# A change to a kernel

A Trainium2 kernel in raw Bass. Each change is traced through the code before it is run; then its result is given, and at the end why.

## The reference

~~~python
import numpy as np
import jax
import jax.numpy as jnp
def _softmax(x, axis=-1):
    return jax.nn.softmax(x, axis=axis)
def _gelu(x):
    return jax.nn.gelu(x, approximate=True)
def _silu(x):
    return jax.nn.silu(x)
def _sigmoid(x):
    return jax.nn.sigmoid(x)
def _layernorm(x, axis=-1, eps=1e-05):
    m = jnp.mean(x, axis=axis, keepdims=True)
    v = jnp.var(x, axis=axis, keepdims=True)
    return (x - m) / jnp.sqrt(v + eps)
def _scatter_add(tgt, idx, src, axis=0):
    return tgt.at[idx].add(src)
def _segment_sum(src, seg, n):
    return jax.ops.segment_sum(src, seg, n)
kernel_name = 'mk_adj_preln_d1_adj_r2_e39c36'
def setup_inputs(seed: int=0):
    np.random.seed(seed)
    _w = jnp.asarray
    def _rec_inputs():
        import jax
        import jax.numpy as jnp
        _gk = jax.random.key(seed)
        x = -0.0005207 + 1.001 * jax.random.normal(jax.random.fold_in(_gk, 1), (4096, 128), jnp.float32)
        _w = (1.0 + jnp.arange(4096, dtype=jnp.float32)) ** (-0.5)
        _w = _w / _w.mean()
        _pij = jnp.clip(0.00390625 * _w[:, None] * _w[None, :], 0.0, 1.0)
        _a = jax.random.uniform(jax.random.fold_in(_gk, 2), (4096, 4096)) < _pij
        adj = _a.astype(jnp.int32)
        return (x, adj)
    x, adj = _rec_inputs()
    def _L0_gnn_setup():
        import jax, jax.numpy as jnp
        import numpy as np
        ALPHA = 0.2
        NEG_INF = -9000000000000000.0
        key = jax.random.key(seed)
        k1, k2, k3, k4 = jax.random.split(key, 4)
        N, F_in, F_out = (4096, 128, 128)
        x = jax.random.normal(k1, (N, F_in), dtype=jnp.float32)
        adj = jax.random.randint(k2, (N, N), 0, 2, dtype=jnp.int32)
        W = jax.random.normal(k3, (F_in, F_out), dtype=jnp.float32) * (1.0 / np.sqrt(F_in))
        a = jax.random.normal(k4, (2 * F_out, 1), dtype=jnp.float32) * 0.05
        return {'x': x, 'adj': adj, 'W': W, 'a': a}
    _L0_gnn_all = _L0_gnn_setup()
    _L0_gnn_in = {k: v for k, v in _L0_gnn_all.items() if k in ('W', 'a')}
    del _L0_gnn_all
    return {'x': x, 'adj': adj, 'L0_gnn_W': _L0_gnn_in['W'], 'L0_gnn_a': _L0_gnn_in['a']}
def reference(x, adj, L0_gnn_W, L0_gnn_a):
    import jax
    import jax.numpy as jnp
    def _L0_gnn_ref(x, adj, W, a):
        import jax, jax.numpy as jnp
        import numpy as np
        ALPHA = 0.2
        NEG_INF = -9000000000000000.0
        h = x @ W
        F_out = h.shape[1]
        a1 = a[:F_out, 0]
        a2 = a[F_out:, 0]
        s1 = h @ a1
        s2 = h @ a2
        e = jax.nn.leaky_relu(s1[:, None] + s2[None, :], negative_slope=ALPHA)
        scores = jnp.where(adj > 0, e, NEG_INF)
        attention = jax.nn.softmax(scores, axis=1)
        h_prime = attention @ h
        return jax.nn.elu(h_prime)
    h = jnp.maximum(_layernorm(x, axis=-1), 0.0)
    x = x + _L0_gnn_ref(h, adj, L0_gnn_W, L0_gnn_a)
    return x
_drawn_inputs = setup_inputs
def setup_inputs(seed=0):
    import zlib
    import numpy as np
    out = dict(_drawn_inputs(seed))
    spreads = {}
    factors = {}
    for name, (base, spread) in spreads.items():
        noise = np.random.default_rng([zlib.crc32(name.encode()), seed]).standard_normal(out[name].shape)
        drawn = base * np.exp(spread * noise) if base else spread * noise
        out[name] = jnp.asarray(drawn.astype(out[name].dtype))
    for name, factor in factors.items():
        out[name] = (out[name] * factor).astype(out[name].dtype)
    return out
~~~

## The kernel

This version passes the check below.

~~~python
import concourse.bass as bass
from concourse import mybir
from contextlib import ExitStack
def gat_kernel(nc: bass.Bass, x: bass.AP, adj: bass.AP, adjT: bass.AP, W: bass.AP, wT: bass.AP, a: bass.AP,
               out: bass.AP):
    import math
    fp32 = mybir.dt.float32
    fp16 = mybir.dt.float16
    bf16 = mybir.dt.bfloat16
    i32 = mybir.dt.int32
    ALU = mybir.AluOpType
    ACT = mybir.ActivationFunctionType
    AX = mybir.AxisListType
    P = 128
    N, F = x.shape
    T = N // P
    GT = 4
    G = T // GT
    CHUNK = (1, 1, 2, 2, 2)
    C = len(CHUNK)
    UNITS = ((0, 1), (1, 2), (2, 4), (4, 6), (6, 7), (7, 8))
    ST = 8
    S = T // ST
    SC = ST * P
    SH = SC // 2
    HB = ST // 2
    QB = ST // 4
    R = 16
    WR = 8
    XN = 4
    D = F + 1
    S1, NS2, H0, H1 = 0, 1, 2, F + 2
    HC = F + 2
    HW = F + 3
    EPS = 1e-5
    SLOPE = 0.2
    NEG = -9000000000000000.0
    LOGTOP = 11 * math.log(2.0)
    LOGSCALE = 10 * math.log(2.0)
    TRUNC = 1.0 - 2.0 ** -11
    FP16_TOP = 65000.0
    GB = 2
    GB0 = 4
    LOW_AT = 4
    LAST = 4
    LAST0 = 2
    WARM = 30
    WARM_TURN = (6, 14, 10)
    AHEAD = 8
    COPY_AT, ELU_AT, ADD_AT, OUT_AT = 5, (9, 11, 13, 15), 2, 20
    TINY = 2.0 ** -76
    MEAN = 2.0 ** -4
    TINY_BLOCK = T - LAST - 1
    SMAX = 3.75
    BITS = 2 * SC * 0.25 + 0.5
    RUNNING = math.log(2.0)
    NORM2_MAX, NORM2_MIN = 7.5, 2.0 ** -8
    x_v = x.rearrange("(p t) f -> p t f", p=P)
    out_v = out.rearrange("(p t) f -> p t f", p=P)
    adj_v = adj.rearrange("(p t) n -> t p n", p=P)
    ctx = ExitStack()
    with ctx:
        def sb(name, shape, dt=fp32):
            return ctx.enter_context(nc.sbuf_tensor(name, shape, dt))
        def sem(name):
            return ctx.enter_context(nc.semaphore(name))
        xs = sb("xs", [P, T, F])
        xm = sb("xm", [P, ST, F])
        ww = sb("ww", [P, HC])
        wT_sb = sb("wT_sb", [P, F])
        a_sb = sb("a_sb", [P, 2])
        ident = sb("ident", [P, P])
        bst = sb("bst", [P, T, 6])
        mv = sb("mv", [P, T, 2])
        logv = sb("logv", [P, T])
        rstd = sb("rstd", [P, T])
        shift = sb("shift", [P, T])
        ysum = sb("ysum", [P, G + 1])
        square = sb("square", [P, P])
        mean_rows = sb("mean_rows", [P, D], fp16)
        tiny = sb("tiny", [P, P], bf16)
        hs = sb("hs", [P, T, HW])
        norm2 = sb("norm2", [P, 1])
        low = sb("low", [P, 1])
        runmin = sb("runmin", [P, 1])
        bias_v = sb("bias_v", [P, 1])
        ext = sb("ext", [P, 3])
        viol = sb("viol", [P, 7])
        flag = sb("flag", [P, 1], i32)
        cqf = sb("cqf", [P, T, 2])
        cqp = sb("cqp", [P, T, 2])
        vf = sb("vf", [P, T])
        cp = sb("cp", [P, N])
        gs = sb("gs", [P, T, 2 * D], fp16)
        ring = sb("ring", [P, R, SC], i32)
        junk = sb("junk", [P, 2, 2, SC], bf16)
        bits = sb("bits", [P, S * T // 2])
        w = sb("w", [P, WR, SC])
        xn = w[:, WR - 3:WR - 1, :].rearrange("p b (g k f) -> p (b g) k f", g=2, k=GT)
        yT = w[:, WR - 1, :].rearrange("p (g n) -> p g n", g=2)
        acc = sb("acc", [P, ST, D])
        rt = sb("rt", [P, ST])
        res = sb("res", [P, ST, F])
        en = sb("en", [P, ST, F])
        c_rows = en[0:T - ST, 0, :]
        scratch = nc.dram_tensor("c_scratch", [T - ST, P], fp32)
        row_adj = ring[:, 0:4, :].rearrange("p k n -> p (k n)")
        scores = w[:, 0:4, :].rearrange("p b n -> p (b n)")
        penalty = ring[:, 4:8, :].rearrange("p k n -> p (k n)").bitcast(fp32)
        scores_t = scores.rearrange("p (q t) -> p t q", t=T)
        s2_bc = cp[:, :]
        s2_bc_t = cp[:, :].rearrange("p (q t) -> p t q", t=T)
        late = w[:, WR - 1, :]
        probs_T = late[:, 0:GT * P]
        g_hp = late[:, 512:512 + F]
        g_en = late[:, 512 + F:512 + 2 * F]
        g_res = late[:, 512 + 2 * F:512 + 3 * F]
        g_cols = late[:, 512 + 3 * F:512 + 3 * F + 4]
        neg_max, den = g_cols[:, 0:1], g_cols[:, 1:2]
        ps = ctx.enter_context(nc.psum_tensor("ps", [P, 8, 512], fp32))
        cqp16 = cqp[:, :, :].bitcast(fp16).rearrange("p t (c h) -> p t c h", h=2)
        w16 = [w[:, k, :].bitcast(fp16).rearrange("p (n h) -> p n h", h=2) for k in range(WR)]
        x_in = [sem(f"x_in{c}") for c in range(C)]
        a_in = sem("a_in")
        w_in = sem("w_in")
        adj_in = [sem(f"adj_in{k}") for k in range(R)]
        out_done = sem("out_done")
        last_out = sem("last_out")
        ident_zero = sem("ident_zero")
        ident_ready = sem("ident_ready")
        consts_ready = sem("consts_ready")
        wa_mm = sem("wa_mm")
        ww_ready = sem("ww_ready")
        norm_ready = sem("norm_ready")
        stats_step = sem("stats_step")
        var_ready = sem("var_ready")
        log_ready = sem("log_ready")
        rstd_ready = sem("rstd_ready")
        shift_ready = sem("shift_ready")
        xn_pool = sem("xn_pool")
        xn_dve = sem("xn_dve")
        xT_ready = sem("xT_ready")
        yT_ready = sem("yT_ready")
        h_mm = sem("h_mm")
        h_act = sem("h_act")
        ysum_ready = sem("ysum_ready")
        mean_mm = sem("mean_mm")
        mean_hi = sem("mean_hi")
        mean_ready = sem("mean_ready")
        low_ready = sem("low_ready")
        low_turned = sem("low_turned")
        bias_ready = sem("bias_ready")
        dve_step = sem("dve_step")
        viol_ready = sem("viol_ready")
        viol_turned = sem("viol_turned")
        flag_ready = sem("flag_ready")
        cq_exp = sem("cq_exp")
        cq_hi = sem("cq_hi")
        cq_ready = sem("cq_ready")
        v_ready = sem("v_ready")
        c_turned = sem("c_turned")
        c_copied = sem("c_copied")
        rows_turned = sem("rows_turned")
        rows_ready = sem("rows_ready")
        rows_out = sem("rows_out")
        c_in = sem("c_in")
        g_hi = sem("g_hi")
        g_lo = sem("g_lo")
        bits_ready = sem("bits_ready")
        w_ready = sem("w_ready")
        w_half = sem("w_half")
        w_used = sem("w_used")
        acc_done = sem("acc_done")
        hi_copied = sem("hi_copied")
        acc_ready = sem("acc_ready")
        rt_ready = sem("rt_ready")
        exp_ready = sem("exp_ready")
        relu_ready = sem("relu_ready")
        elu_ready = sem("elu_ready")
        en_free = sem("en_free")
        acc_free = sem("acc_free")
        xm_ready = sem("xm_ready")
        last_relu = sem("last_relu")
        relu_x = sem("relu_x")
        last_res = sem("last_res")
        gen_col = sem("gen_col")
        gen_row = sem("gen_row")
        gen_s2 = sem("gen_s2")
        gen_adj = sem("gen_adj")
        gen_step = sem("gen_step")
        gen_scores = sem("gen_scores")
        gen_probs = sem("gen_probs")
        gen_turned = sem("gen_turned")
        gen_copied = sem("gen_copied")
        gen_num = sem("gen_num")
        gen_min = sem("gen_min")
        gen_exp = sem("gen_exp")
        gen_res = sem("gen_res")
        gen_out = sem("gen_out")
        DVE_TILES = [1, 1, 1, 1, 1, 1, 1, 3]
        RUN_GROUPS = 3
        EARLY_BANKS, LATE_BANKS = (0, 1, 6, 7), ((2, 3), (4, 5))
        block = ctx.enter_context(nc.Block())
        def unit_of(g):
            return [a <= g < b for a, b in UNITS].index(True)
        def h_tiles(g):
            v = ps[:, 2 + 2 * (g % 2):4 + 2 * (g % 2), 0:2 * HC].rearrange("p b (k c) -> p b k c", k=2)
            return hs[:, g * GT:(g + 1) * GT, 0:HC].rearrange("p (b k) c -> p b k c", k=2), v
        def chosen(eng):
            eng.wait_ge(flag_ready, 1)
            return eng.value_load(flag[0:1, 0:1], min_val=0, max_val=1)
        @block.sync
        def _(sp):
            at = 0
            for c in range(C):
                b = slice(at * GT, (at + CHUNK[c]) * GT)
                sp.dma_start(xs[:, b, :], x_v[:, b, :]).then_inc(x_in[c], 16)
                at += CHUNK[c]
            for n in range(S * T):
                if n >= R:
                    sp.wait_ge(w_ready, n - R + 1)
                    sp.wait_ge(bits_ready, (n - R) // 2 + 1)
                sp.dma_start(ring[:, n % R, :], adjT[n]).then_inc(adj_in[n % R], 16)
            for half in range(2):
                sp.wait_ge(last_res, 2 * half + 2)
                t = (S - 1) * ST + half * HB
                sp.dma_start(out_v[:, t:t + HB, :], res[:, half * HB:(half + 1) * HB, :]).then_inc(last_out, 16)
            general = chosen(sp)
            sp.wait_ge(last_out, 32)
            with sp.If(general == 1):
                sp.wait_ge(w_ready, S * T)
                sp.wait_ge(bits_ready, S * T // 2)
                sp.dma_start(row_adj, adj_v[0]).then_inc(gen_adj, 16)
                with sp.Fori(1, T) as t:
                    sp.wait_ge(gen_scores, t)
                    sp.dma_start(row_adj, adj_v[t]).then_inc(gen_adj, 16)
        @block.gpsimd
        def _(pool):
            nc.gpsimd.memset(ident[:, :], 0.0).then_inc(ident_zero, 1)
            pool.wait_ge(ident_zero, 1)
            nc.gpsimd.affine_select(out=ident[:, :], in_=ident[:, :], compare_op=ALU.not_equal, fill=1.0,
                                    base=0, pattern=[[-1, P]], channel_multiplier=1).then_inc(ident_ready, 1)
            nc.gpsimd.memset(mean_rows[:, F:D], N * MEAN / 2)
            nc.gpsimd.memset(tiny[:, :], TINY / 64)
            nc.gpsimd.memset(hs[:, :, H1:HW], 1.0).then_inc(consts_ready, 1)
            nc.gpsimd.memset(acc[:, :, F], 1.0).then_inc(acc_free, 1)
            for g in range(G):
                pool.wait_ge(shift_ready, unit_of(g) + 1)
                if g >= XN:
                    pool.wait_ge(xT_ready, g - XN + 1)
                for k in range(GT - DVE_TILES[g]):
                    t = g * GT + k
                    last = nc.gpsimd.tensor_scalar(xn[:, g % XN, k, :], xs[:, t, :], rstd[:, t:t + 1],
                                                   shift[:, t:t + 1], ALU.mult, ALU.add)
                last.then_inc(xn_pool, 1)
            pool.wait_ge(rows_ready, 1)
            pool.dma_start(scratch[:, :], c_rows).then_inc(rows_out, 16)
            pool.wait_ge(rows_out, 16)
            pool.dma_start(cp[:, SC:N], scratch[:, :].rearrange("t q -> (t q)").partition_broadcast(P)).then_inc(c_in, 16)
            with pool.Fori(0, S - 1) as s:
                pool.wait_ge(elu_ready, s + 1)
                nc.gpsimd.tensor_tensor(res[:, :, :], en[:, :, :], xs[:, bass.ds(s * ST, ST), :],
                                        ALU.add).then_inc(en_free, 1)
                pool.wait_ge(en_free, s + 1)
                pool.dma_start(out_v[:, bass.ds((s + 1) * ST - ST, ST), :], res[:, :, :]).then_inc(out_done, 16)
                pool.wait_ge(out_done, s * 16 + 16)
            pool.wait_ge(xm_ready, 1)
            for k in range(4):
                b = slice(k * QB, (k + 1) * QB)
                pool.wait_ge(last_relu, k + 1)
                nc.gpsimd.tensor_tensor(res[:, b, :], res[:, b, :], xm[:, b, :], ALU.add).then_inc(relu_x, 1)
            general = chosen(pool)
            with pool.If(general == 1):
                pool.wait_ge(last_out, 32)
                with pool.Fori(0, T) as t:
                    pool.wait_ge(gen_res, t + 1)
                    pool.dma_start(out_v[:, bass.ds(t, 1), :], g_res.unsqueeze(1)).then_inc(gen_out, 16)
                pool.wait_ge(gen_out, 16 * T)
        @block.tensor
        def _(pe):
            def turn(g):
                pe.wait_ge(xn_pool, g + 1)
                pe.wait_ge(xn_dve, g + 1)
                if g >= 2:
                    pe.wait_ge(yT_ready, g - 1)
                for k in range(GT):
                    last = nc.tensor.transpose(ps[:, g % 2, k * P:(k + 1) * P], xn[:, g % XN, k, :], ident[:, :])
                last.then_inc(xT_ready, 1)
            def c_wide(n):
                for k in range(GT):
                    last = nc.tensor.transpose(ps[:, 6 + n, k * P:(k + 1) * P],
                                               cqp[:, n * GT + k, 0:1].to_broadcast([P, P]), ident[:, :])
                last.then_inc(c_turned, 1)
            pe.wait_ge(ident_ready, 1)
            for k in range(WARM):
                nc.tensor.transpose(ps[:, 7, 0:P], ident[:, :], ident[:, :])
            def keep_warm(n):
                for _ in range(n):
                    nc.tensor.matmul(ps[:, 6, 0:P], tiny[:, :], tiny[:, :], start=True, stop=True)
            pe.wait_ge(w_in, 32)
            pe.wait_ge(a_in, 16)
            nc.tensor.matmul(ps[:, 7, 0:2], wT_sb[:, :], a_sb[:, :], start=True, stop=True).then_inc(wa_mm, 1)
            pe.wait_ge(consts_ready, 1)
            keep_warm(WARM_TURN[0])
            turn(0)
            keep_warm(WARM_TURN[1])
            pe.wait_ge(ww_ready, 1)
            for g in range(G):
                if g + 1 < G:
                    turn(g + 1)
                pe.wait_ge(yT_ready, g + 1)
                if g >= 2:
                    pe.wait_ge(h_act, g - 1)
                if g == LOW_AT + 2:
                    pe.wait_ge(bias_ready, 1)
                for k in range(GT):
                    last = nc.tensor.matmul(ps[:, 2 + 2 * (g % 2) + k // 2, (k % 2) * HC:(k % 2 + 1) * HC],
                                            yT[:, g % 2, k * P:(k + 1) * P], ww[:, :], start=True, stop=True)
                last.then_inc(h_mm, 1)
                if g == 1:
                    keep_warm(WARM_TURN[2])
                if g == 2:
                    pe.wait_ge(cq_ready, 1)
                    c_wide(0)
                    c_wide(1)
                if g == LOW_AT:
                    pe.wait_ge(low_ready, 1)
                    nc.tensor.transpose(ps[:, 3 + 2 * (LOW_AT % 2), 512 - P:512], low[:, :].to_broadcast([P, P]),
                                        ident[:, :]).then_inc(low_turned, 1)
            def products(s, first, jb, banks, ends=False):
                if banks[0] == 0:
                    if first:
                        pe.wait_ge(g_lo, jb + 1)
                    if first and jb == TINY_BLOCK:
                        pe.wait_ge(mean_ready, 1)
                    if jb == T - 1:
                        pe.wait_ge(w_half, s + 1)
                    else:
                        pe.wait_ge(w_ready, s * T + (jb + 1))
                if banks[0] == HB and jb == T - 1:
                    pe.wait_ge(w_ready, s * T + T)
                for i in banks:
                    hi = w16[jb % WR][:, i * P:(i + 1) * P, 1]
                    lo = w16[jb % WR][:, i * P:(i + 1) * P, 0]
                    nc.tensor.matmul(ps[:, i, 0:2 * D], hi, gs[:, jb, :], start=(jb == 0), stop=False)
                    if jb == TINY_BLOCK:
                        nc.tensor.matmul(ps[:, i, 0:D], tiny[:, :], mean_rows[:, :], start=False, stop=False)
                    last = nc.tensor.matmul(ps[:, i, 0:D], lo, gs[:, jb, 0:D], start=False, stop=(jb == T - 1))
                if jb == T - 1:
                    last.then_inc(acc_done, 1)
                elif ends:
                    last.then_inc(w_used, 1)
            def quarters(s, first):
                for quarter in range(4):
                    for jb in range(T - (LAST0 if first else LAST), T):
                        products(s, first, jb, range(quarter * QB, (quarter + 1) * QB), quarter == 3)
            pe.wait_ge(c_copied, 2)
            pe.wait_ge(yT_ready, G)
            for jb in range(GB0):
                products(0, True, jb, EARLY_BANKS)
            pe.wait_ge(h_act, G)
            pe.wait_ge(ysum_ready, 1)
            nc.tensor.matmul(ps[:, 4, 0:F], square[:, :], ww[:, H0:H1], start=True, stop=True).then_inc(mean_mm, 1)
            pe.wait_ge(cq_ready, 2)
            nc.tensor.transpose(ps[0:T - ST, 5, 0:P], cqp[:, ST:T, 0], ident[:, :]).then_inc(rows_turned, 1)
            for jb in range(GB0):
                products(0, True, jb, LATE_BANKS[0])
            pe.wait_ge(mean_ready, 1)
            pe.wait_ge(rows_ready, 1)
            for jb in range(GB0):
                products(0, True, jb, LATE_BANKS[1], True)
            for jb in range(GB0, T - LAST0, GB):
                for half in range(2):
                    for k in range(GB):
                        products(0, True, jb + k, range(half * HB, (half + 1) * HB), half == 1)
            quarters(0, True)
            with pe.Fori(1, S) as s:
                for jb in range(0, T - LAST, GB):
                    for half in range(2):
                        if jb == 0:
                            pe.wait_ge(acc_ready, (s - 1) * 2 + (half + 1))
                        for k in range(GB):
                            products(s, False, jb + k, range(half * HB, (half + 1) * HB), half == 1)
                quarters(s, False)
            pe.wait_ge(viol_ready, 1)
            pe.wait_ge(acc_ready, (S - 1) * 2 + 1)
            nc.tensor.transpose(ps[0:1, 0, 0:P], viol[:, 0:1], ident[:, :]).then_inc(viol_turned, 1)
            general = chosen(pe)
            with pe.If(general == 1):
                pe.wait_ge(acc_ready, (S - 1) * 2 + 4)
                pe.wait_ge(exp_ready, S - 1 + 4)
                with pe.Fori(0, T) as t:
                    pe.wait_ge(gen_col, t + 1)
                    nc.tensor.matmul(ps[:, 0, 0:P], square[:, :], ident[:, :], start=True, stop=True).then_inc(gen_row, 1)
                with pe.Fori(0, T) as t:
                    pe.wait_ge(gen_probs, t + 1)
                    for g in range(G):
                        for k in range(GT):
                            last = nc.tensor.transpose(ps[:, 0, k * P:(k + 1) * P], scores_t[:, g * GT + k, :],
                                                       ident[:, :])
                        last.then_inc(gen_turned, 1)
                        pe.wait_ge(gen_copied, t * G + (g + 1))
                        for k in range(GT):
                            j = g * GT + k
                            last = nc.tensor.matmul(ps[:, 1, 0:F], probs_T[:, k * P:(k + 1) * P], hs[:, j, H0:H1],
                                                    start=(j == 0), stop=(j == T - 1))
                    last.then_inc(gen_num, 1)
        @block.scalar
        def _(act):
            nc.scalar.preload_act_table_set("natural_log_exp_and_others")
            act.dma_start(a_sb[:, :], a).then_inc(a_in, 16)
            act.dma_start(wT_sb[:, :], wT).then_inc(w_in, 16)
            act.dma_start(ww[:, H0:H1], W).then_inc(w_in, 16)
            def deviations(u):
                act.wait_ge(var_ready, u + 1)
                b = slice(UNITS[u][0] * GT, UNITS[u][1] * GT)
                nc.scalar.activation(logv[:, b], mv[:, b, 1], ACT.Ln, bias=EPS).then_inc(log_ready, 1)
                act.wait_ge(log_ready, u + 1)
                nc.scalar.activation(rstd[:, b], logv[:, b], ACT.Exp, scale=-0.5).then_inc(rstd_ready, 1)
            def rectify(g):
                act.wait_ge(xT_ready, g + 1)
                if g >= 2:
                    act.wait_ge(h_mm, g - 1)
                nc.scalar.activation(yT[:, g % 2, :], ps[:, g % 2, :], ACT.Relu,
                                     accum_out=ysum[:, g:g + 1]).then_inc(yT_ready, 1)
            def read_h(g):
                act.wait_ge(h_mm, g + 1)
                to, of = h_tiles(g)
                nc.scalar.copy(to, of).then_inc(h_act, 1)
            def factors(b):
                nc.scalar.activation(cqf[:, b, :], hs[:, b, S1:NS2 + 1], ACT.Exp, bias=LOGTOP,
                                     scale=1.0 - SLOPE).then_inc(cq_exp, 1)
            def g_high(t):
                act.wait_ge(v_ready, 1 if t < RUN_GROUPS * GT else 2)
                nc.scalar.activation(gs[:, t, 0:D], hs[:, t, H0:HW], ACT.Copy, scale=vf[:, t:t + 1]).then_inc(g_hi, 1)
            def test_bits(s, pair, first):
                for k in (2 * pair, 2 * pair + 1):
                    act.wait_ge(adj_in[k % R], 16 * (s * (T // R) + (k // R + 1)))
                if not (first and pair < 2):
                    act.wait_ge(bits_ready, s * (T // 2) + (pair - 1))
                k = 2 * pair % R
                nc.scalar.activation(junk[:, pair % 2, :, :], ring[:, k:k + 2, :], ACT.Square, bias=-0.5,
                                     accum_out=bits[:, bass.ds(s * (T // 2) + pair, 1)]).then_inc(bits_ready, 1)
            deviations(0)
            deviations(1)
            rectify(0)
            deviations(2)
            rectify(1)
            read_h(0)
            deviations(3)
            read_h(1)
            act.wait_ge(h_act, 2)
            factors(slice(0, ST))
            rectify(2)
            deviations(4)
            rectify(3)
            read_h(2)
            deviations(5)
            rectify(4)
            rectify(5)
            read_h(3)
            rectify(6)
            rectify(7)
            act.wait_ge(bias_ready, 1)
            nc.scalar.activation(vf[:, 0:RUN_GROUPS * GT], hs[:, 0:RUN_GROUPS * GT, NS2], ACT.Exp, bias=bias_v[:, :],
                                 scale=-1.0).then_inc(v_ready, 1)
            act.wait_ge(consts_ready, 1)
            g_high(0)
            read_h(4)
            g_high(1)
            read_h(5)
            g_high(2)
            read_h(6)
            g_high(3)
            read_h(7)
            act.wait_ge(h_act, G)
            factors(slice(ST, T))
            nc.scalar.activation(vf[:, RUN_GROUPS * GT:T], hs[:, RUN_GROUPS * GT:T, NS2], ACT.Exp, bias=bias_v[:, :],
                                 scale=-1.0).then_inc(v_ready, 1)
            g_high(4)
            act.wait_ge(mean_mm, 1)
            nc.scalar.mul(mean_rows[:, 0:F], ps[:, 4, 0:F], MEAN).then_inc(mean_hi, 1)
            act.wait_ge(rows_turned, 1)
            nc.scalar.copy(c_rows, ps[0:T - ST, 5, 0:P]).then_inc(rows_ready, 1)
            for t in range(GB0 + 1, AHEAD):
                g_high(t)
            def copy_high(s):
                act.wait_ge(acc_free, s + 1)
                for half in range(2):
                    act.wait_ge(acc_done, s * 4 + (2 * half + 2))
                    b = half * HB
                    nc.scalar.copy(acc[:, b:b + HB, :], ps[:, b:b + HB, 0:D]).then_inc(hi_copied, 1)
            def elu_part(s, part):
                if part == 0:
                    act.wait_ge(rt_ready, s + 1)
                    act.wait_ge(en_free, s)
                if part == 2:
                    act.wait_ge(exp_ready, s + 1)
                for b in range((part % 2) * HB, (part % 2 + 1) * HB):
                    if part < 2:
                        last = nc.scalar.activation(en[:, b, :], acc[:, b, 0:F], ACT.Exp, scale=rt[:, b:b + 1])
                    else:
                        last = nc.scalar.activation(acc[:, b, 0:F], acc[:, b, 0:F], ACT.Relu, scale=rt[:, b:b + 1])
                if part == 1:
                    last.then_inc(exp_ready, 1)
                if part == 3:
                    last.then_inc(relu_ready, 1)
            def rounds(s, first):
                for jb in range(T):
                    if jb % 2 == 1:
                        test_bits(s, jb // 2, first)
                    if first and jb + AHEAD < T:
                        g_high(jb + AHEAD)
                    if jb == COPY_AT and not first:
                        copy_high(s - 1)
                    if not first and jb in ELU_AT:
                        elu_part(s - 1, ELU_AT.index(jb))
            rounds(0, True)
            with act.Fori(1, S) as s:
                rounds(s, False)
            act.wait_ge(w_in, 32)
            act.wait_ge(mean_mm, 1)
            nc.scalar.activation(square[:, :], wT_sb[:, :], ACT.Square, accum_out=norm2[:, :]).then_inc(norm_ready, 1)
            nc.scalar.activation(xm[:, :, :], xs[:, (S - 1) * ST:T, :], ACT.Identity, bias=-1.0).then_inc(xm_ready, 1)
            act.wait_ge(acc_free, S)
            act.wait_ge(en_free, S - 1)
            for k in range(4 + 1):
                if k < 4:
                    b = slice(k * QB, (k + 1) * QB)
                    act.wait_ge(acc_done, (S - 1) * 4 + k + 1)
                    nc.scalar.copy(acc[:, b, :], ps[:, b, 0:D]).then_inc(hi_copied, 1)
                if k >= 1:
                    act.wait_ge(rt_ready, (S - 1) + k)
                    for b in range((k - 1) * QB, k * QB):
                        last = nc.scalar.activation(en[:, b, :], acc[:, b, 0:F], ACT.Exp, scale=rt[:, b:b + 1])
                    last.then_inc(exp_ready, 1)
            general = chosen(act)
            with act.If(general == 1):
                with act.Fori(0, T) as t:
                    act.wait_ge(gen_scores, t + 1)
                    nc.scalar.activation(scores, scores, ACT.Exp, bias=neg_max, accum_out=den).then_inc(gen_probs, 1)
                    for g in range(G):
                        act.wait_ge(gen_turned, t * G + (g + 1))
                        nc.scalar.copy(probs_T, ps[:, 0, :]).then_inc(gen_copied, 1)
                    act.wait_ge(gen_min, t + 1)
                    nc.scalar.activation(g_en, g_en, ACT.Exp).then_inc(gen_exp, 1)
        @block.vector
        def _(dve):
            steps = [0]
            def step(ins):
                steps[0] += 1
                ins.then_inc(dve_step, 1)
                dve.wait_ge(dve_step, steps[0])
            first_of = [sum(CHUNK[:c]) for c in range(C)]
            def moments(g):
                if g in first_of:
                    dve.wait_ge(x_in[first_of.index(g)], 16)
                for t in range(g * GT, (g + 1) * GT):
                    nc.vector.bn_stats(bst[:, t, :], xs[:, t, :]).then_inc(stats_step, 1)
            def aggregate(u):
                dve.wait_ge(stats_step, UNITS[u][1] * GT)
                for t in range(UNITS[u][0] * GT, UNITS[u][1] * GT):
                    last = nc.vector.bn_aggr(mv[:, t, :], bst[:, t, :])
                last.then_inc(var_ready, 1)
            def shifts(u):
                b = slice(UNITS[u][0] * GT, UNITS[u][1] * GT)
                dve.wait_ge(rstd_ready, u + 1)
                nc.vector.scalar_tensor_tensor(shift[:, b], mv[:, b, 0], -1.0, rstd[:, b], ALU.mult,
                                               ALU.mult).then_inc(shift_ready, 1)
            def normalise(g):
                dve.wait_ge(rstd_ready, unit_of(g) + 1)
                if g >= XN:
                    dve.wait_ge(xT_ready, g - XN + 1)
                for k in range(GT - DVE_TILES[g], GT):
                    t = g * GT + k
                    last = nc.vector.tensor_scalar(xn[:, g % XN, k, :], xs[:, t, :], mv[:, t, 0:1],
                                                   rstd[:, t:t + 1], ALU.subtract, ALU.mult)
                last.then_inc(xn_dve, 1)
            def c_copy(n):
                dve.wait_ge(c_turned, n + 1)
                nc.vector.tensor_copy(cp[:, n * SH:(n + 1) * SH], ps[:, 6 + n, :]).then_inc(c_copied, 1)
            def split(n, b):
                dve.wait_ge(cq_exp, n)
                nc.vector.tensor_scalar(cqp16[:, b, :, 1], cqf[:, b, :], FP16_TOP, TRUNC, ALU.min,
                                        ALU.mult).then_inc(cq_hi, 1)
                dve.wait_ge(cq_hi, n)
                nc.vector.scalar_tensor_tensor(cqp16[:, b, :, 0], cqf[:, b, :], FP16_TOP, cqp16[:, b, :, 1], ALU.min,
                                               ALU.subtract).then_inc(cq_ready, 1)
            moments(0)
            aggregate(0)
            moments(1)
            shifts(0)
            normalise(0)
            aggregate(1)
            moments(2)
            dve.wait_ge(wa_mm, 1)
            nc.vector.tensor_copy(ww[:, S1:S1 + 1], ps[:, 7, 0:1])
            nc.vector.tensor_scalar(ww[:, NS2:NS2 + 1], ps[:, 7, 1:2], -1.0, None, ALU.mult).then_inc(ww_ready, 1)
            shifts(1)
            normalise(1)
            moments(3)
            aggregate(2)
            moments(4)
            shifts(2)
            normalise(2)
            moments(5)
            normalise(3)
            aggregate(3)
            moments(6)
            shifts(3)
            normalise(4)
            aggregate(4)
            split(1, slice(0, ST))
            moments(7)
            shifts(4)
            normalise(5)
            aggregate(5)
            normalise(6)
            shifts(5)
            normalise(G - 1)
            dve.wait_ge(h_act, RUN_GROUPS)
            nc.vector.tensor_reduce(low[:, :], hs[:, 0:RUN_GROUPS * GT, NS2], AX.X, ALU.min).then_inc(low_ready, 1)
            c_copy(0)
            c_copy(1)
            dve.wait_ge(low_turned, 1)
            step(nc.vector.tensor_reduce(runmin[:, :], ps[:, 3 + 2 * (LOW_AT % 2), 512 - P:512], AX.X, ALU.min))
            nc.vector.tensor_scalar(bias_v[:, :], runmin[:, :], LOGSCALE, None, ALU.add).then_inc(bias_ready, 1)
            def weights(s, jb, first):
                if first and jb == 0:
                    dve.wait_ge(c_copied, 2)
                if first and jb == WR - 3:
                    dve.wait_ge(xT_ready, G)
                if first and jb == WR - 1:
                    dve.wait_ge(h_mm, G)
                if not first and jb == 0:
                    dve.wait_ge(c_in, 16)
                dve.wait_ge(adj_in[jb % R], 16 * (s * (T // R) + (jb // R + 1)))
                if jb >= WR:
                    dve.wait_ge(w_used, s * (T - 1) + (jb - WR + 1))
                elif not first and jb < WR - 1:
                    dve.wait_ge(w_used, (s - 1) * (T - 1) + (T - WR + jb + 1))
                elif not first:
                    dve.wait_ge(acc_done, s * 4)
                if jb == T - 1:
                    nc.vector.scalar_tensor_tensor(
                        w[:, jb % WR, 0:SH], cp[:, bass.ds(s * SC, SH)], cqp[:, jb, 1:2],
                        ring[:, jb % R, 0:SH], ALU.max, ALU.mult).then_inc(w_half, 1)
                    nc.vector.scalar_tensor_tensor(
                        w[:, jb % WR, SH:SC], cp[:, bass.ds(s * SC + SH, SH)], cqp[:, jb, 1:2],
                        ring[:, jb % R, SH:SC], ALU.max, ALU.mult).then_inc(w_ready, 1)
                else:
                    nc.vector.scalar_tensor_tensor(
                        w[:, jb % WR, :], cp[:, bass.ds(s * SC, SC)], cqp[:, jb, 1:2],
                        ring[:, jb % R, :], ALU.max, ALU.mult).then_inc(w_ready, 1)
            def g_low(t):
                dve.wait_ge(g_hi, t + 1)
                nc.vector.scalar_tensor_tensor(gs[:, t, D:2 * D], hs[:, t, H0:HW], vf[:, t:t + 1], gs[:, t, 0:D],
                                               ALU.mult, ALU.subtract).then_inc(g_lo, 1)
            weights(0, 0, True)
            weights(0, 1, True)
            g_low(0)
            g_low(1)
            weights(0, 2, True)
            g_low(2)
            dve.wait_ge(yT_ready, G)
            step(nc.vector.reduce_sum(ysum[:, G:G + 1], ysum[:, 0:G], AX.X))
            nc.vector.tensor_copy(square[:, :], ysum[:, G:G + 1].to_broadcast([P, P])).then_inc(ysum_ready, 1)
            weights(0, 3, True)
            g_low(3)
            split(2, slice(ST, T))
            dve.wait_ge(mean_hi, 1)
            nc.vector.scalar_tensor_tensor(mean_rows[64:P, 0:F], ps[64:P, 4, 0:F], MEAN, mean_rows[64:P, 0:F],
                                           ALU.mult, ALU.subtract).then_inc(mean_ready, 1)
            for jb in range(GB0, T):
                weights(0, jb, True)
                g_low(jb)
            def add_low(s):
                for half in range(2):
                    dve.wait_ge(hi_copied, s * 2 + (half + 1))
                    b = slice(half * HB, (half + 1) * HB)
                    nc.vector.tensor_tensor(acc[:, b, :], acc[:, b, :], ps[:, b, D:2 * D], ALU.add).then_inc(acc_ready, 1)
            with dve.Fori(1, S) as s:
                for jb in range(T):
                    weights(s, jb, False)
                    if jb == ADD_AT:
                        add_low(s - 1)
                    if jb == ADD_AT + 1:
                        dve.wait_ge(acc_ready, s * 2)
                        nc.vector.reciprocal(rt[:, :], acc[:, :, F]).then_inc(rt_ready, 1)
                    if jb == OUT_AT:
                        dve.wait_ge(relu_ready, s)
                        nc.vector.scalar_tensor_tensor(en[:, :, :], en[:, :, :], -1.0, acc[:, :, 0:F], ALU.add,
                                                       ALU.min).then_inc(acc_free, 1)
                        dve.wait_ge(acc_free, s + 1)
                        dve.sem_inc(elu_ready, 1)
            dve.wait_ge(norm_ready, 1)
            nc.vector.tensor_reduce(ext[:, 0:1], hs[:, :, S1:NS2 + 1], AX.XY, ALU.max)
            nc.vector.tensor_reduce(ext[:, 1:2], hs[:, :, NS2], AX.X, ALU.min)
            dve.wait_ge(bits_ready, S * T // 2)
            nc.vector.reduce_max(ext[:, 2:3], bits[:, :], AX.X)
            nc.vector.tensor_scalar(viol[:, 3:4], norm2[:, :], -NORM2_MAX, None, ALU.add)
            step(nc.vector.tensor_scalar(viol[:, 4:5], norm2[:, :], -1.0, NORM2_MIN, ALU.mult, ALU.add))
            nc.vector.tensor_scalar(viol[:, 6:7], ext[:, 2:3], -BITS, None, ALU.add)
            nc.vector.tensor_scalar(viol[:, 1:2], ext[:, 0:1], -SMAX, None, ALU.add)
            nc.vector.tensor_scalar(viol[:, 2:3], ext[:, 1:2], -1.0, -SMAX, ALU.mult, ALU.add)
            step(nc.vector.scalar_tensor_tensor(viol[:, 5:6], runmin[:, :], -RUNNING, ext[:, 1:2], ALU.add, ALU.subtract))
            nc.vector.reduce_max(viol[:, 0:1], viol[:, 1:7], AX.X).then_inc(viol_ready, 1)
            for k in range(4 + 1):
                if k < 4:
                    b = slice(k * QB, (k + 1) * QB)
                    dve.wait_ge(hi_copied, (S - 1) * 2 + k + 1)
                    nc.vector.tensor_tensor(acc[:, b, :], acc[:, b, :], ps[:, b, D:2 * D],
                                            ALU.add).then_inc(acc_ready, 1)
                    dve.wait_ge(acc_ready, (S - 1) * 2 + k + 1)
                    nc.vector.reciprocal(rt[:, b], acc[:, b, F]).then_inc(rt_ready, 1)
                    dve.wait_ge(rt_ready, (S - 1) + k + 1)
                    if k == 0:
                        dve.wait_ge(out_done, 16 * (S - 1))
                    for i in range(k * QB, (k + 1) * QB):
                        last = nc.vector.tensor_scalar(res[:, i, :], acc[:, i, 0:F], rt[:, i:i + 1], 0.0,
                                                       ALU.mult, ALU.max)
                    last.then_inc(last_relu, 1)
                if k >= 1:
                    b = slice((k - 1) * QB, k * QB)
                    dve.wait_ge(exp_ready, S - 1 + k)
                    dve.wait_ge(relu_x, k)
                    nc.vector.scalar_tensor_tensor(res[:, b, :], en[:, b, :], 1.0, res[:, b, :], ALU.min,
                                                   ALU.add).then_inc(last_res, 1)
            dve.wait_ge(viol_turned, 1)
            step(nc.vector.reduce_max(viol[0:1, 0:1], ps[0:1, 0, 0:P], AX.X))
            nc.vector.tensor_scalar(flag[0:1, :], viol[0:1, 0:1], 0.0, None, ALU.is_gt).then_inc(flag_ready, 1)
            general = chosen(dve)
            with dve.If(general == 1):
                dve.wait_ge(acc_done, S * 4)
                dve.wait_ge(last_out, 32)
                dve.wait_ge(mean_mm, 1)
                with dve.Fori(0, T) as t:
                    nc.vector.tensor_scalar(square[:, :], hs[:, bass.ds(t, 1), NS2].to_broadcast([P, P]), -1.0, None,
                                            ALU.mult).then_inc(gen_col, 1)
                    dve.wait_ge(gen_row, t + 1)
                    nc.vector.tensor_copy(s2_bc_t[:, bass.ds(t, 1), :],
                                          ps[:, 0, 0:P].unsqueeze(1)).then_inc(gen_s2, 1)
                    dve.wait_ge(gen_s2, t + 1)
                STEPS = 8
                def row_tile(t, first):
                    done = [0]
                    def gstep(ins):
                        done[0] += 1
                        ins.then_inc(gen_step, 1)
                        dve.wait_ge(gen_step, t * STEPS + done[0])
                    dve.wait_ge(gen_adj, 16 * (t + 1))
                    nc.vector.tensor_scalar(penalty, row_adj, 0.0, NEG, ALU.is_le, ALU.mult)
                    gstep(nc.vector.tensor_scalar(scores, s2_bc, hs[:, bass.ds(t, 1), S1], None, ALU.add))
                    gstep(nc.vector.scalar_tensor_tensor(scores, scores, SLOPE, scores, ALU.mult, ALU.max))
                    gstep(nc.vector.tensor_tensor(scores, scores, penalty, ALU.add))
                    gstep(nc.vector.reduce_max(g_cols[:, 2:3], scores, AX.X))
                    nc.vector.tensor_scalar(neg_max, g_cols[:, 2:3], -1.0, None, ALU.mult).then_inc(gen_scores, 1)
                    dve.wait_ge(gen_probs, t + 1)
                    gstep(nc.vector.reciprocal(g_cols[:, 3:4], den))
                    dve.wait_ge(gen_num, t + 1)
                    if not first:
                        dve.wait_ge(gen_out, 16 * t)
                    gstep(nc.vector.tensor_scalar(g_hp, ps[:, 1, 0:F], g_cols[:, 3:4], None, ALU.mult))
                    nc.vector.tensor_scalar(g_en, g_hp, 0.0, None, ALU.min).then_inc(gen_min, 1)
                    dve.wait_ge(gen_exp, t + 1)
                    gstep(nc.vector.tensor_scalar(g_hp, g_hp, 0.0, -1.0, ALU.max, ALU.add))
                    gstep(nc.vector.tensor_tensor(g_hp, g_hp, g_en, ALU.add))
                    nc.vector.tensor_tensor(g_res.unsqueeze(1), g_hp.unsqueeze(1), xs[:, bass.ds(t, 1), :],
                                            ALU.add).then_inc(gen_res, 1)
                row_tile(0, True)
                with dve.Fori(1, T) as t:
                    row_tile(t, False)
    return nc
def kernel(x, adj, L0_gnn_W, L0_gnn_a):
    import numpy as _np
    import concourse.bacc as _bacc
    from concourse import mybir as _mybir
    from concourse.bass_utils import run_bass_kernel_spmd as _run
    nc = _bacc.Bacc("TRN2", target_bir_lowering=False, num_devices=1)
    x, adj, W, a = (_np.asarray(v) for v in (x, adj, L0_gnn_W, L0_gnn_a))
    blocks = adj.reshape(128, 4, 8, 128, 32).transpose(1, 4, 3, 2, 0).reshape(128, 128, 1024)
    arrays = {
        "x": _np.ascontiguousarray(x),
        "adj": _np.ascontiguousarray(adj),
        "adjT": _np.ascontiguousarray(blocks),
        "W": _np.ascontiguousarray(W),
        "wT": _np.ascontiguousarray(W.T),
        "a": _np.ascontiguousarray(a.reshape(2, 128).T),
    }
    args = [nc.dram_tensor(f"in_{n}", v.shape, _mybir.dt.from_np(v.dtype), kind="ExternalInput").ap()
            for n, v in arrays.items()]
    args.append(nc.dram_tensor("out", x.shape, _mybir.dt.float32, kind="ExternalOutput").ap())
    gat_kernel(nc, *args)
    r = _run(nc, [{f"in_{n}": v for n, v in arrays.items()}], core_ids=[0])
    return r.results[0]["out"]
~~~

## The check

Each version is built for the chip and then run in the instruction-level simulator with its race detector on. The run must end, and the outputs must be finite and agree with the reference within bounds. A version can fail by a data race, a semaphore race, a deadlock, NaN or inf, wrong values, a read of memory that it has not written, or a refusal by the build. The simulator fills memory that was never written with NaN and refuses most reads of bytes that still belong to an earlier tile.

## Change 1, to the kernel above

~~~diff
--- before.py
+++ after.py
@@ -41,13 +41,13 @@
     FP16_TOP = 65000.0
     GB = 2
     GB0 = 4
-    LOW_AT = 4
+    LOW_AT = 3
     LAST = 4
-    LAST0 = 2
+    LAST0 = 1
     WARM = 30
     WARM_TURN = (6, 14, 10)
     AHEAD = 8
-    COPY_AT, ELU_AT, ADD_AT, OUT_AT = 5, (9, 11, 13, 15), 2, 20
+    COPY_AT, ELU_AT, ADD_AT, OUT_AT = 1, (9, 11, 13, 15), (2, 1, 2, 2), 20
     TINY = 2.0 ** -76
     MEAN = 2.0 ** -4
     TINY_BLOCK = T - LAST - 1
@@ -159,7 +159,8 @@
         cq_ready = sem("cq_ready")
         v_ready = sem("v_ready")
         c_turned = sem("c_turned")
-        c_copied = sem("c_copied")
+        c_act = sem("c_act")
+        c_dve = sem("c_dve")
         rows_turned = sem("rows_turned")
         rows_ready = sem("rows_ready")
         rows_out = sem("rows_out")
@@ -354,7 +355,8 @@
                 for quarter in range(4):
                     for jb in range(T - (LAST0 if first else LAST), T):
                         products(s, first, jb, range(quarter * QB, (quarter + 1) * QB), quarter == 3)
-            pe.wait_ge(c_copied, 2)
+            pe.wait_ge(c_act, 1)
+            pe.wait_ge(c_dve, 1)
             pe.wait_ge(yT_ready, G)
             for jb in range(GB0):
                 products(0, True, jb, EARLY_BANKS)
@@ -371,7 +373,7 @@
                 products(0, True, jb, LATE_BANKS[1], True)
             for jb in range(GB0, T - LAST0, GB):
                 for half in range(2):
-                    for k in range(GB):
+                    for k in range(min(GB, T - LAST0 - jb)):
                         products(0, True, jb + k, range(half * HB, (half + 1) * HB), half == 1)
             quarters(0, True)
             with pe.Fori(1, S) as s:
@@ -457,16 +459,18 @@
             read_h(2)
             deviations(5)
             rectify(4)
+            act.wait_ge(c_turned, 1)
+            nc.scalar.copy(cp[:, 0:SH], ps[:, 6, :]).then_inc(c_act, 1)
             rectify(5)
             read_h(3)
-            rectify(6)
-            rectify(7)
             act.wait_ge(bias_ready, 1)
             nc.scalar.activation(vf[:, 0:RUN_GROUPS * GT], hs[:, 0:RUN_GROUPS * GT, NS2], ACT.Exp, bias=bias_v[:, :],
                                  scale=-1.0).then_inc(v_ready, 1)
+            rectify(6)
+            read_h(4)
             act.wait_ge(consts_ready, 1)
             g_high(0)
-            read_h(4)
+            rectify(7)
             g_high(1)
             read_h(5)
             g_high(2)
@@ -478,11 +482,12 @@
             nc.scalar.activation(vf[:, RUN_GROUPS * GT:T], hs[:, RUN_GROUPS * GT:T, NS2], ACT.Exp, bias=bias_v[:, :],
                                  scale=-1.0).then_inc(v_ready, 1)
             g_high(4)
+            g_high(5)
             act.wait_ge(mean_mm, 1)
             nc.scalar.mul(mean_rows[:, 0:F], ps[:, 4, 0:F], MEAN).then_inc(mean_hi, 1)
             act.wait_ge(rows_turned, 1)
             nc.scalar.copy(c_rows, ps[0:T - ST, 5, 0:P]).then_inc(rows_ready, 1)
-            for t in range(GB0 + 1, AHEAD):
+            for t in range(GB0 + 2, AHEAD):
                 g_high(t)
             def copy_high(s):
                 act.wait_ge(acc_free, s + 1)
@@ -576,9 +581,6 @@
                     last = nc.vector.tensor_scalar(xn[:, g % XN, k, :], xs[:, t, :], mv[:, t, 0:1],
                                                    rstd[:, t:t + 1], ALU.subtract, ALU.mult)
                 last.then_inc(xn_dve, 1)
-            def c_copy(n):
-                dve.wait_ge(c_turned, n + 1)
-                nc.vector.tensor_copy(cp[:, n * SH:(n + 1) * SH], ps[:, 6 + n, :]).then_inc(c_copied, 1)
             def split(n, b):
                 dve.wait_ge(cq_exp, n)
                 nc.vector.tensor_scalar(cqp16[:, b, :, 1], cqf[:, b, :], FP16_TOP, TRUNC, ALU.min,
@@ -617,17 +619,18 @@
             aggregate(5)
             normalise(6)
             shifts(5)
-            normalise(G - 1)
             dve.wait_ge(h_act, RUN_GROUPS)
             nc.vector.tensor_reduce(low[:, :], hs[:, 0:RUN_GROUPS * GT, NS2], AX.X, ALU.min).then_inc(low_ready, 1)
-            c_copy(0)
-            c_copy(1)
+            normalise(G - 1)
+            dve.wait_ge(c_turned, 2)
+            nc.vector.tensor_copy(cp[:, SH:SC], ps[:, 7, :]).then_inc(c_dve, 1)
             dve.wait_ge(low_turned, 1)
             step(nc.vector.tensor_reduce(runmin[:, :], ps[:, 3 + 2 * (LOW_AT % 2), 512 - P:512], AX.X, ALU.min))
             nc.vector.tensor_scalar(bias_v[:, :], runmin[:, :], LOGSCALE, None, ALU.add).then_inc(bias_ready, 1)
             def weights(s, jb, first):
                 if first and jb == 0:
-                    dve.wait_ge(c_copied, 2)
+                    dve.wait_ge(c_act, 1)
+                    dve.wait_ge(c_dve, 1)
                 if first and jb == WR - 3:
                     dve.wait_ge(xT_ready, G)
                 if first and jb == WR - 1:
@@ -658,33 +661,36 @@
                                                ALU.mult, ALU.subtract).then_inc(g_lo, 1)
             weights(0, 0, True)
             weights(0, 1, True)
+            weights(0, 2, True)
             g_low(0)
             g_low(1)
-            weights(0, 2, True)
+            weights(0, 3, True)
             g_low(2)
             dve.wait_ge(yT_ready, G)
             step(nc.vector.reduce_sum(ysum[:, G:G + 1], ysum[:, 0:G], AX.X))
             nc.vector.tensor_copy(square[:, :], ysum[:, G:G + 1].to_broadcast([P, P])).then_inc(ysum_ready, 1)
-            weights(0, 3, True)
             g_low(3)
+            weights(0, 4, True)
+            g_low(4)
             split(2, slice(ST, T))
-            dve.wait_ge(mean_hi, 1)
-            nc.vector.scalar_tensor_tensor(mean_rows[64:P, 0:F], ps[64:P, 4, 0:F], MEAN, mean_rows[64:P, 0:F],
-                                           ALU.mult, ALU.subtract).then_inc(mean_ready, 1)
-            for jb in range(GB0, T):
+            for jb in range(GB0 + 1, T):
+                g_low(jb)
                 weights(0, jb, True)
-                g_low(jb)
+                if jb == 2 * GB0:
+                    dve.wait_ge(mean_hi, 1)
+                    nc.vector.scalar_tensor_tensor(mean_rows[64:P, 0:F], ps[64:P, 4, 0:F], MEAN, mean_rows[64:P, 0:F],
+                                                   ALU.mult, ALU.subtract).then_inc(mean_ready, 1)
             def add_low(s):
                 for half in range(2):
                     dve.wait_ge(hi_copied, s * 2 + (half + 1))
                     b = slice(half * HB, (half + 1) * HB)
                     nc.vector.tensor_tensor(acc[:, b, :], acc[:, b, :], ps[:, b, D:2 * D], ALU.add).then_inc(acc_ready, 1)
-            with dve.Fori(1, S) as s:
+            def super_tile(s, add_at):
                 for jb in range(T):
                     weights(s, jb, False)
-                    if jb == ADD_AT:
+                    if jb == add_at:
                         add_low(s - 1)
-                    if jb == ADD_AT + 1:
+                    if jb == add_at + 1:
                         dve.wait_ge(acc_ready, s * 2)
                         nc.vector.reciprocal(rt[:, :], acc[:, :, F]).then_inc(rt_ready, 1)
                     if jb == OUT_AT:
@@ -693,6 +699,9 @@
                                                        ALU.min).then_inc(acc_free, 1)
                         dve.wait_ge(acc_free, s + 1)
                         dve.sem_inc(elu_ready, 1)
+            super_tile(1, ADD_AT[1])
+            with dve.Fori(2, S) as s:
+                super_tile(s, ADD_AT[2])
             dve.wait_ge(norm_ready, 1)
             nc.vector.tensor_reduce(ext[:, 0:1], hs[:, :, S1:NS2 + 1], AX.XY, ALU.max)
             nc.vector.tensor_reduce(ext[:, 1:2], hs[:, :, NS2], AX.X, ALU.min)
~~~

### Trace

1. The diff, in order.
- Constants: `LOW_AT` 4→3 (the spare columns move from bank 3 to bank 5), `LAST0` 2→1, `COPY_AT` 5→1, `ADD_AT` becomes a tuple.
- Semaphores: `c_copied` becomes `c_act` and `c_dve`, and the tensor queue waits for both.
- Tensor queue: the grouped first-pass loop clips its inner range.
- Scalar queue: copies bank 6 to `cp[:, 0:SH]`. `rectify(6)`, `rectify(7)` and `read_h(4)` move around the `bias_ready` wait. `g_high(5)` comes earlier.
- Vector queue: `c_copy` is removed, with its `c_turned` waits. Bank 7 is copied after `normalise(G - 1)`. The `low` reduction comes earlier.
- Vector first pass: `weights` and `g_low` are reordered, and the `mean_ready` producer moves into the loop at `jb == 2 * GB0`.
- Vector later passes: `super_tile(1, ADD_AT[1])` is peeled and `Fori(2, S)` follows.

2. `LOW_AT = 3`: can the prologue block? The tensor queue at g=3 issues `turn(4)`, h(3), then waits `low_ready`. The vector queue gives it after `h_act >= 3`, which `read_h(2)` supplies. It also comes after `shifts(5)`, which needs `rstd_ready >= 6` from `deviations(5)`. Both scalar calls precede `rectify(4)` and `rectify(5)`, so g=3 passes. At g=5 the tensor queue needs `yT_ready >= 6`, `h_act >= 4` and `bias_ready`. The scalar queue runs `rectify(5)` and `read_h(3)` before its own `bias_ready` wait, and the vector queue needs only `xT_ready >= 4`, `c_turned >= 2` and `low_turned`. All are available.

3. Scalar reorder, later groups. `rectify(6)` needs `xT_ready >= 7`, from `turn(6)` at g=5, and `h_mm >= 5`. `read_h(4)` then gives `h_act = 5`, which h(6) needs. `rectify(7)` needs `turn(7)` at g=6 and `h_mm >= 6`. g=7 needs `h_act >= 6`, from `read_h(5)`. No cycle stands there.

4. Does the `low` transpose into bank 5 meet `read_h(3)` on banks 4 and 5? `read_h(3)` follows `rectify(5)`, which waits for `turn(5)`, issued at g=4 after the transpose at g=3. The Trainium skill's TensorE page says that matmuls complete in program order, so that write is finished. The vector read `ps[:, 5, 384:512]` for `runmin` waits only for `low_turned`, and `read_h(3)` no longer lies in a bank different from that read. Nothing orders these two reads of bank 5. The skill's PSUM page counts a read against a read of one bank and quadrant as a collision. This is a possible fault that depends on timing.

5. The `cp` copies. `c_wide(0)` fills bank 6 and increments `c_turned` to 1; `c_wide(1)` fills bank 7 and takes it to 2. The scalar queue reads bank 6 at 1 and writes `cp[:, 0:512]`. The vector queue reads bank 7 at 2 and writes `cp[:, 512:1024]`. `weights(0, 0)` waits for both new semaphores, and so does the tensor queue before it writes banks 6 and 7. Both halves have a writer before the first read.

6. `LAST0 = 1`: the grouped loop covers jb 4..30. At jb=30 the inner range is `min(2, 32 - 1 - 30) = 1`, so block 30 is used once, and `quarters` takes block 31. `w_used` still counts 31 per pass: 4 from blocks 0..3 and 27 from 4..30. `TINY_BLOCK` stays 27, inside the grouped part.

7. Vector first pass, early part. `weights(0, 0)` to `weights(0, 4)` use slots 0..4, outside `xn` (slots 5, 6) and `yT` (slot 7). `ysum_ready` comes after `g_low(2)`, whose `g_hi >= 3` is met in the scalar prologue. `g_low(4)` needs `g_high(4)`, and `split(2, ...)` needs `cq_exp >= 2`; both are given before the scalar queue waits for `mean_mm`.

8. The loop from jb=5: is `mean_ready` still reachable? Its lines are
`g_low(jb)`, `weights(0, jb, True)`, then `if jb == 2 * GB0:` the subtraction with `.then_inc(mean_ready, 1)`. With `GB0 = 4` the increment stands after `weights(0, 8, True)`. jb=5 waits `xT_ready >= 8`, jb=6 has no special slot wait, and jb=7 waits `h_mm >= 8`; those pass. At jb=8, `WR = 8`, so
`dve.wait_ge(w_used, s * (T - 1) + (jb - WR + 1))` asks for `0 * 31 + 1 = 1`.

9. Who raises `w_used` to 1? Only `products(..., ends=True)` does, for blocks other than the last. The tensor queue runs blocks 0..3 on `EARLY_BANKS` with `ends=False`, then the mean matmul and the rows transpose, then `LATE_BANKS[0]` with `ends=False`. Next come
`pe.wait_ge(mean_ready, 1)` and `pe.wait_ge(rows_ready, 1)`, and only then `products(0, True, jb, LATE_BANKS[1], True)`. The diff leaves that wait in place. `EARLY_BANKS` and `LATE_BANKS[0]` contribute no increment.

10. The cycle therefore closes. The vector queue stands in `weights(0, 8)` on `w_used >= 1`. The tensor queue stands on `mean_ready >= 1`, whose sole producer follows that vector wait. Could another queue break it? `w_used` and `mean_ready` have no increments on the scalar, Pool or sync queues. In the old order the mean subtraction stood before any block with jb >= 8, so its wait was satisfiable. The new place is one block too late, and both waits are in-order on their queues.

11. Later passes, briefly. `super_tile(1, 1)` calls `add_low(0)` after weights block 1. The scalar `copy_high(0)` at jb=1 needs `acc_free >= 1`, set by Pool, and `acc_done >= 2` and 4, from the first pass. The Python integer s=1 makes plain slice starts. `Fori(2, S)` covers s=2 and 3, and the semaphore values continue at `s * 2`. Those passes add no second problem.

12. Weighing: the bank 5 reads in step 4 may meet, depending on timing and on how read pairs are checked. The cycle in steps 8 to 10 needs no timing and holds on every schedule, in the first pass. The forecast is that the run stops with the vector and tensor queues waiting on each other.

Verdict before the run: it deadlocks (chance of passing: 3 in 100).

### Result

The version failed with a data race.

~~~text
PsumBankConflict: PSUM bank conflict (core 0): Activation READ(ps) and the earlier DVE READ(ps) both use PSUM bank 5, partitions 0-31, and nothing orders them: the earlier instruction is DVE instruction #87 and engine Activation is only synchronized with DVE instructions through #82.
Prior Instruction I-2736 : DVE TensorReduce wait:S[low_turned]>=1 out=[dt.float32@runmin_set:[[1, 128], [1, 1]]] in=[dt.float32@ps_set+2944:[[4096, 128], [1, 128]]] op=AluOpType.min axis=AxisListType.X  update:S[dve_step]++1
Current Instruction I-2165 : ACT TensorCopy wait:S[h_mm]>=4 out=[dt.float32@hs_set+1572:[[4192, 128], [131, 4], [1, 130]]] in=[dt.float32@ps_set+2048:[[4096, 128], [512, 2], [1, 260]]]  update:S[h_act]++1
~~~

## Trying a fix

Step 4 found it: I-2736 reads `ps` from 2944 = 5 * 512 + 384, while I-2165, `read_h(3)`, covers banks 4 and 5; Activation knows DVE through #82, not #87. Waiting `bias_ready` first orders them. The cycle of steps 8 to 10 is real and needs its own edit.

~~~diff
--- before.py
+++ after.py
@@ -463,6 +463,6 @@
             nc.scalar.copy(cp[:, 0:SH], ps[:, 6, :]).then_inc(c_act, 1)
             rectify(5)
+            act.wait_ge(bias_ready, 1)
             read_h(3)
-            act.wait_ge(bias_ready, 1)
             nc.scalar.activation(vf[:, 0:RUN_GROUPS * GT], hs[:, 0:RUN_GROUPS * GT, NS2], ACT.Exp, bias=bias_v[:, :],
                                  scale=-1.0).then_inc(v_ready, 1)
@@ -677,5 +677,5 @@
                 g_low(jb)
                 weights(0, jb, True)
-                if jb == 2 * GB0:
+                if jb == WR - 1:
                     dve.wait_ge(mean_hi, 1)
                     nc.vector.scalar_tensor_tensor(mean_rows[64:P, 0:F], ps[64:P, 4, 0:F], MEAN, mean_rows[64:P, 0:F],
~~~

`bias_ready` follows the `runmin` read and needs nothing from `read_h(3)`, so the swap adds no cycle; the tensor queue at g=5 still gets `h_act >= 4`. With the mean subtraction after block 7, `mean_ready` precedes the first `w_used` wait at block 8, and `mean_hi` needs only blocks 0 to 3. The remaining risk is an unseen ordering gap in the peeled pass; its counts agree: 31 uses, four `acc_done`. Chance of passing: 88 in 100.

The patched version passed the check.

The pass confirms that both hunks together leave neither the conflict nor a hang; the patched version was not run on a chip. The patch cures the fault. It gives up any overlap of `read_h(3)` with the `runmin` reduction, and puts the mean subtraction after block 7 instead of block 8. No run tested either hunk alone, so the need for the second rests on the code. No other printed place needs mending.

## Why change 1 failed

The rule, from the message and the Trainium skill's PSUM page: two engines that read one bank and quadrant need an order, even at disjoint columns. Before the change the reduction used bank 3: `h_act >= 3` put `read_h(2)` before the transpose, and `read_h(4)` came after the `bias_ready` wait. A chip would be harmed whenever the reads overlap; whether they would here was not run.

The trace in hindsight. Step 4 found the exact pair, and said "Nothing orders these two reads of bank 5", but called it "a possible fault that depends on timing". Step 12 then put the cycle first. It weighed the pair by timing and left open how read pairs are checked, though the check runs with the detector on and the message objects to missing order. The pair also lies in the prologue, before `weights(0, 8, True)`, so it is met earlier than the cycle.

Steps 8 to 10 hold by the code, but no run showed that hang.

To carry over. When a constant moves a scratch region to another PSUM bank, list every other engine's access to that bank in the same quadrants, reads included, and find the wait that orders each pair. Rank an unordered pair that is reached first ahead of a later deadlock, since the detector asks for order.
